# A change to a kernel

A Trainium2 kernel in raw Bass. Each change is traced through the code before it is run; then its result is given, and at the end why.

## The inputs

From the reference program:

~~~python
kernel_name = 'mk_early_fusion_d1_tok_img1024_r4_0a5bd6'
~~~

The reference program's inputs, by name, type and shape:

~~~text
x: float32 [32, 64, 256, 4]
txt: float32 [32, 128, 256]
L0_tok_Wq_w: float32 [64, 64]
L0_tok_Wq_b: float32 [64]
L0_tok_Wk_w: float32 [64, 64]
L0_tok_Wk_b: float32 [64]
L0_tok_Wv_w: float32 [64, 64]
L0_tok_Wv_b: float32 [64]
L0_tok_w_bias: float32 [256, 256]
L0_tok_out_w: float32 [256, 256]
L0_tok_out_b: float32 [256]
L0_tok_ln_g: float32 [256]
L0_tok_ln_b: float32 [256]
L0_tok_local_mask: bool [256, 256]
L0_attn_Wq: float32 [256, 256]
L0_attn_bq: float32 [256]
L0_attn_Wk: float32 [256, 256]
L0_attn_bk: float32 [256]
L0_attn_Wv: float32 [256, 256]
L0_attn_bv: float32 [256]
L0_attn_Wo: float32 [256, 256]
L0_attn_bo: float32 [256]
L0_attn_temperature: float32 []
L0_attn_landmark_idx: int32 [64]
L0_ffn_W1: float32 [256, 1024]
L0_ffn_b1: float32 [1024]
L0_ffn_A1: float32 [3, 256, 8]
L0_ffn_B1: float32 [3, 8, 1024]
L0_ffn_R1: float32 [256, 3]
L0_ffn_W2: float32 [1024, 256]
L0_ffn_b2: float32 [256]
L0_ffn_A2: float32 [3, 1024, 8]
L0_ffn_B2: float32 [3, 8, 256]
L0_ffn_R2: float32 [1024, 3]
~~~

## The kernel

This version passes the check below. Parts that the changes do not touch are left out, as marked.

~~~python
from contextlib import ExitStack
import concourse.bass as bass
import numpy as np
from concourse import mybir
ALU = mybir.AluOpType
# ... lines 6 to 11 stand in the diff
N = 32
C, L, HT = 64, 256, 4
M = C * HT
NT = 3
T = NT * P
HA, DA = 16, 16
NL = 64
R = DA + 1
F = 1024
FC = F // P
# ... lines 22 to 27 stand in the diff
REG = 1e-6
def constants(slots):
    hpc = P // slots
    chunks = HA // hpc
    p = np.arange(P)
    col = np.arange(P)
    bd = np.zeros((P, chunks // 2, P), np.float32)
# ... lines 35 to 41 left out
        self.s, self.pair, self.par = s, pair, par
class Signal:
    def __init__(self, sem, per=1):
        self.sem, self.per = sem, per
def wait(eng, signal, x, i=None, back=0):
    count = (x.s - back) * signal.per + (signal.per if i is None else i + 1)
    if isinstance(count, int) and count <= 0:
        return
    eng.wait_ge(signal.sem, count)
def wait_dma(eng, sems, x, back=0):
# ... lines 52 to 55 left out
def idle(block, *engines):
    for name in engines:
        {"tensor": block.tensor, "scalar": block.scalar, "gpsimd": block.gpsimd}[name](lambda eng: None)
def pipeline(eng, stages, peel=4):
    def turn(t, pair, u):
        for skew, step in stages:
            if isinstance(t, int) and not 0 <= t - skew < N:
                continue
            step(Sample(t - skew, pair + (u - skew) // 2, (u - skew) % 2))
    for t in range(peel):
        turn(t, t // 2, t % 2)
    with eng.Fori(peel // 2, N // 2) as pair:
        for u in range(2):
            turn(pair * 2 + u, pair, u)
    for t in range(N, N + peel - 2):
        turn(t, t // 2, t % 2)
class Ring:
    def __init__(self, order, free, banks):
        assert len(order) % NB == 0, len(order)
        self.order, self.free, self.banks = order, free, banks
        self.place = {job[:2]: n for n, job in enumerate(order)}
    def bank(self, stage, i=0):
        return self.banks[self.place[stage, i] % NB]
    def wait(self, eng, stage, i, x, waited=()):
        n = self.place[stage, i]
        own = self.order[n][2]
        turn, back = x.s + own, 0
        while True:
# ... lines 84 to 91 left out
            if before in waited and own - back - skew <= 0:
# ... lines 93 to 95 left out
def landmark_tables(nc, ins, slots, t):
    hpc = P // slots
    with ExitStack() as ctx, nc.Block() as block:
        def sb(name, shape, dt=F32):
            return ctx.enter_context(nc.sbuf_tensor(f"{name}_{slots}", shape, dt))
# ... lines 101 to 108 left out
        same = sb("same", [NL, 2, NL])
# ... lines 110 to 115 left out
        both = sb("both", [NL, 2])
        loaded = t.semaphore("tables_loaded")
        link_sem = t.semaphore("tables_step")
        product = t.semaphore("tables_product")
        loads = [(t.ident[:, :], ins["ident"]), (t.bd[:, :, :], ins[f"bd{slots}"]),
# ... lines 121 to 127 left out
        def _(sy):
            for dst, src in loads:
                sy.dma_start(dst, src).then_inc(loaded, 16)
        @block.vector
        def _(ve):
# ... lines 133 to 137 left out
            ve.wait_ge(loaded, 16 * len(loads))
# ... lines 139 to 152 left out
            ve.wait_ge(product, 1)
# ... lines 154 to 161 left out
            ve.wait_ge(product, 2)
# ... lines 163 to 172 left out
        def _(pe):
            pe.wait_ge(link_sem, known["first"])
            pe.matmul(t.banks[0][0:NL, 0:1], tri[:, 1, :], first[:, :], start=True, stop=True).then_inc(product, 1)
            pe.wait_ge(link_sem, known["all"])
            pe.matmul(t.banks[2][:, 0:2], spread[:, :, :].rearrange("p h k -> p (h k)"), both[:, :],
                      start=True, stop=True)
            for c in range(NT):
                mm = pe.matmul(t.banks[1][:, c * slots:(c + 1) * slots], hot[:, c * P:(c + 1) * P],
                               pick[:, 0:slots], start=True, stop=True, skip_group_check=True)
            mm.then_inc(product, 1)
def count_tokens(nc, ins, number):
    with ExitStack() as ctx, nc.Block() as block:
        def sb(name, shape, dt=F32):
            return ctx.enter_context(nc.sbuf_tensor(name, shape, dt))
# ... lines 187 to 190 left out
        same = sb("count_same", [1, NL, NL])
        earlier = sb("count_earlier", [1, NL])
# ... lines 193 to 198 left out
        def _(sy):
            sy.dma_start(idx[:, :], ins["idx"]).then_inc(loaded, 16)
            sy.dma_start(lower[:, :, :].rearrange("a i j -> a (i j)"), ins["lower"]).then_inc(loaded, 16)
        @block.vector
        def _(ve):
# ... lines 204 to 232 left out
    link(ve.scalar_tensor_tensor(out=gap, in0=gap, scalar=0.25, in1=gap, op0=ALU.mult, op1=ALU.mult))
# ... lines 234 to 237 left out
    for _ in range(3):
        link(ve.tensor_tensor(w, y, y, ALU.mult))
        link(ve.scalar_tensor_tensor(out=w, in0=w, scalar=-0.5, in1=v, op0=ALU.mult, op1=ALU.mult))
        link(ve.scalar_tensor_tensor(out=y, in0=w, scalar=1.5, in1=y, op0=ALU.add, op1=ALU.mult))
    ve.scalar_tensor_tensor(out=neg, in0=total, scalar=-0.5, in1=y, op0=ALU.mult, op1=ALU.mult)\
        .then_inc(made.sem, 1)
def systems_phase(nc, ins, t, slots, spill):
    hpc = P // slots
    CH = HA // hpc
    CPO = CH // 2
    TL = T + slots
    TB = max(1, CH * P // 512)
    TW = CH * P // TB
    ZB = 1 if slots == SMALL else 2
    CZ = CH // ZB
    sfx = f"_{slots}"
    with ExitStack() as ctx, nc.Block() as block:
        def sb(name, shape, dt=F32):
            return ctx.enter_context(nc.sbuf_tensor("a_" + name + sfx, shape, dt))
        def sem(name):
            return t.semaphore("a_" + name)
# ... lines 259 to 270 left out
        X = sb("x", [C + 1, 2, L, HT])
# ... lines 272 to 279 left out
        XN = sb("xn", [P, 2, NT, M])
        XT = sb("xt", [P, 2, TL])
        KT, KS = sb("kt", [P, 2, TL]), sb("ks", [P, 2, TL])
        QT, QS = sb("qt", [P, 2, T]), sb("qs", [P, 2, T])
        VA = sb("va", [P, 2, NT, HA, R])
        LL, LS = sb("ll", [P, CH, P]), sb("ls", [P, CH, P])
# ... lines 286 to 291 left out
        Z = sb("z", [P, 2, CH, R])
        W = sb("w", [P, 2, CH, slots])
        order = ([("kv", 0, 0), ("kv", 1, 0), ("q", 0, 0)] + [("t", i, 2) for i in range(NT * TB)]
# ... lines 295 to 299 left out
        ready = {s: Signal(sem("ready_" + s), n) for s, n in per.items()}
        free = {s: Signal(sem("free_" + s), n) for s, n in per.items()}
        ring = Ring(order, free, t.banks)
        weights = sem("weights")
        mask_ready = sem("mask_ready")
        ew_ready = sem("ew_ready")
        ones_set = sem("ones_set")
# ... lines 307 to 330 left out
        loads = [(wkv[:, :], ins["wkv"]), (wq[:, :], ins["wq_tok"]), (res[:, :, :], ins["res"]),
                 (ow[:, :, :], ins["ow"]), (ew[:, :, :], ins["w_bias"]), (mask8[:, :, :], ins["mask"]),
                 (ln_g[:, :], ins["ln_g"].broadcast_to([P, M])), (ln_b[:, :], ins["ln_b"].broadcast_to([P, M])),
                 (bv[:, :], ins["bv"].broadcast_to([P, M])), (ba["q"][:, :], ins["bq"]), (ba["k"][:, :], ins["bk"])]
# ... lines 335 to 369 left out
        def _(pe):
            def kv(i):
                def step(x):
                    wait_dma(pe, x_loaded, x)
                    ring.wait(pe, "kv", i, x)
                    o = ring.bank("kv", i)[:, :].rearrange("p (a n) -> p a n", a=2)
                    for h in range(HT):
                        mm = pe.matmul(o[:, :, h * C:(h + 1) * C], X[:, x.par, i * P:(i + 1) * P, h],
                                       wkv[:, :].rearrange("p (a n) -> p a n", a=2), start=True, stop=True,
                                       skip_group_check=True)
                    mm.then_inc(ready["kv"].sem, 1)
                return step
            def q(i):
                def step(x):
                    ring.wait(pe, "q", i, x)
                    for h in range(HT):
                        mm = pe.matmul(ring.bank("q")[(h % 2) * C:(h % 2 + 1) * C, (h // 2) * L:(h // 2 + 1) * L],
                                       wq[:, :], X[:, x.par, :, h], start=True, stop=True, skip_group_check=True)
                    mm.then_inc(ready["q"].sem, 1)
                return step
            def mix(stage, which):
                def step(x):
                    wait(pe, free["kv"] if which else ek_made, x)
                    ring.wait(pe, stage, 0, x)
                    for hp in range(2):
                        for sc in range(2):
                            mm = pe.matmul(ring.bank(stage)[:, hp * L:(hp + 1) * L],
                                           EK[:, x.par, sc, which, hp * P:(hp + 1) * P], ew[:, sc, :],
                                           start=(sc == 0), stop=(sc == 1), skip_group_check=True)
                    mm.then_inc(ready[stage].sem, 1)
# ... lines 400 to 414 left out
            def xt(i):
                def step(x):
                    wait(pe, xn_made, x)
                    ring.wait(pe, "xt", i, x)
                    o = ring.bank("xt", i)
                    for c in range(NT):
                        pe.transpose(o[:, c * P:(c + 1) * P], XN[:, x.par, c, i * P:(i + 1) * P], t.ident[:, :])
                    for c in range(NT):
                        mm = pe.matmul(o[:, T:T + P], XN[:, x.par, c, i * P:(i + 1) * P], t.gather[:, c, :],
                                       start=(c == 0), stop=(c == NT - 1), skip_group_check=True)
                    mm.then_inc(ready["xt"].sem, 1)
                return step
            def project(stage, i):
                w, width = (wa["k"], TL) if stage == "ak" else (wa["q"], T)
                def step(x):
                    wait(pe, free["xt"], x)
                    ring.wait(pe, stage, i, x, ("xt",))
                    for kc in range(2):
                        mm = pe.matmul(ring.bank(stage, i)[:, 0:width], w[:, kc, i * P:(i + 1) * P],
                                       XT[:, kc, 0:width], start=(kc == 0), stop=(kc == 1))
                    mm.then_inc(ready[stage].sem, 1)
                return step
            def v(i):
                def step(x):
                    ring.wait(pe, "v", i, x)
                    for kc in range(2):
                        mm = pe.matmul(ring.bank("v", i)[:, 0:M], XT[:, kc, i * P:(i + 1) * P], wa["v"][:, kc, :],
                                       start=(kc == 0), stop=(kc == 1))
                    mm.then_inc(ready["v"].sem, 1)
                return step
            def ln(i):
                def step(x):
                    wait(pe, ls_made, x)
                    ring.wait(pe, "ln", i, x)
                    for c in range(CH):
                        mm = pe.matmul(ring.bank("ln")[:, c:c + 1], LS[:, c, :], t.ones[:, :], start=True,
                                       stop=True, skip_group_check=True)
                    mm.then_inc(ready["ln"].sem, 1)
                return step
            def distance(stage, i):
                src, sq, width, made = (KT, KS, TL, "ak") if stage == "ck" else (QT, QS, T, "aq")
                def step(x):
                    wait(pe, free[made], x)
                    wait(pe, ll_made, x)
                    ring.wait(pe, stage, i, x, (made,))
                    o = ring.bank(stage, i)[:, 0:width]
                    pe.matmul(o, LL[:, i, :], src[:, i // CPO, 0:width], start=True, stop=False)
                    pe.matmul(o, t.bd[:, i % CPO, :], sq[:, i // CPO, 0:width], start=False, stop=True)\
                        .then_inc(ready[stage].sem, 1)
                return step
            def turned(i):
                c, b = i // TB, i % TB
                def step(x):
                    wait(pe, pk_made, x)
                    ring.wait(pe, "t", i, x)
                    for n in range(TW // P):
                        mm = pe.transpose(ring.bank("t", i)[:, n * P:(n + 1) * P],
                                          PK[:, x.par, b * (TW // P) + n, c * P:(c + 1) * P], t.ident[:, :])
                    mm.then_inc(ready["t"].sem, 1)
                return step
            def z(i):
                def step(x):
# ... lines 477 to 479 left out
                    for n in range(CZ):
                        c = i * CZ + n
                        for k in range(NT):
                            mm = pe.matmul(ring.bank("z", i)[:, n * hpc * R:(n + 1) * hpc * R],
# ... lines 484 to 496 left out
        def _(act):
# ... lines 498 to 523 left out
            def take_xt(x):
                for i in range(2):
                    wait(act, ready["xt"], x, i)
                    wait(act, ready["v"], x, back=1)
                    act.activation(XT[:, i, :], ring.bank("xt", i)[:, 0:TL], ACT.Copy).then_inc(free["xt"].sem, 1)
# ... lines 529 to 548 left out
            def take_ln(x):
                wait(act, ready["ln"], x)
                wait(act, free["cq"], x, back=1)
                act.activation(LN[:, :], ring.bank("ln")[:, 0:CH], ACT.Copy).then_inc(free["ln"].sem, 1)
# ... lines 553 to 567 left out
        def _(po):
            po.memset(VA[:, :, :, :, DA:R], 1.0).then_inc(ones_set, 1)
            po.wait_ge(weights, 16 * len(loads))
            def affine(x):
                wait(po, free["h"], x)
                wait(po, xn_made, x, back=2)
                wait_dma(po, h_stored, x, back=2)
                po.tensor_tensor(H[:, x.par, 0:2, :], H0[:, :, :], ln_g[:, :].unsqueeze(1).broadcast_to([P, 2, M]),
                                 ALU.mult).then_inc(hg_made.sem, 1)
                wait(po, hg_made, x)
                wait_dma(po, txt_loaded, x)
                po.tensor_tensor(H[:, x.par, 0:2, :], H[:, x.par, 0:2, :],
                                 ln_b[:, :].unsqueeze(1).broadcast_to([P, 2, M]), ALU.add).then_inc(h_made.sem, 1)
            def system(x):
                wait(po, pk_made, x)
                wait_dma(po, w_stored, x, back=2)
# ... lines 584 to 586 left out
                wait(po, w0_made, x)
                po.tensor_tensor(W[:, x.par, :, :], W[:, x.par, :, :],
                                 t.regd[:, :].unsqueeze(1).broadcast_to([P, CH, slots]), ALU.add).then_inc(w_made.sem, 1)
            pipeline(po, [(0, affine), (1, system)])
        @block.vector
        def _(ve):
            ve.wait_ge(weights, 16 * len(loads))
            ve.tensor_copy(maskf[:, :, :], mask8[:, :, :].bitcast(U8)).then_inc(mask_ready, 1)
            ve.wait_ge(mask_ready, 1)
            ve.tensor_tensor(maskf[:, :, :], maskf[:, :, :], ew[:, :, :], ALU.mult).then_inc(mask_ready, 1)
            ve.wait_ge(ones_set, 1)
            def v_exp_k(x):
                for i in range(2):
                    wait(ve, ek_made, x, i)
                    wait(ve, ready["num"], x, back=2)
                    ve.tensor_tensor(EK[:, x.par, i, 1, :], EK[:, x.par, i, 0, :], ring.bank("kv", i)[:, M:2 * M],
                                     ALU.mult).then_inc(free["kv"].sem, 1)
            def y(x):
# ... lines 605 to 607 left out
                ve.scalar_tensor_tensor(out=DE[:, :, :], in0=EQ[:, x.par, :, :], scalar=1.0,
                                        in1=ring.bank("den")[:, :].rearrange("p (a l) -> p a l", a=2),
                                        op0=ALU.add, op1=ALU.mult).then_inc(free["den"].sem, 1)
# ... lines 611 to 632 left out
            def landmarks(x):
# ... lines 634 to 636 left out
                for i in range(CH):
                    ve.scalar_tensor_tensor(
# ... lines 639 to 641 left out
                        op0=ALU.mult, op1=ALU.mult).then_inc(ll_made.sem, 1)
# ... lines 643 to 669 left out
            def right_sides(x):
                for i in range(ZB):
# ... lines 672 to 676 left out
                    ve.tensor_tensor(ZM[:, :, :, :],
                                     ring.bank("z", i)[:, 0:CZ * hpc * R].rearrange("p (c h r) -> p c h r", c=CZ, h=hpc),
                                     t.bz[:, :, :].unsqueeze(1).broadcast_to([P, CZ, hpc, R]), ALU.mult)\
# ... lines 680 to 682 left out
                    own = Z[:, x.par, i * CZ:(i + 1) * CZ, :]
                    ve.tensor_reduce(own, ZM[:, :, :, :].rearrange("p c h r -> p c r h"), AX_X, ALU.add)\
                        .then_inc(zr_made.sem, 1)
                    wait(ve, zr_made, x, i)
# ... lines 687 to 693 stand in the diff
    sfx = f"_{slots}"
    with ExitStack() as ctx, nc.Block() as block:
        def sb(name, shape, dt=F32):
            return ctx.enter_context(nc.sbuf_tensor("s_" + name + sfx, shape, dt))
        def sem(name):
            return t.semaphore("s_" + name)
        A = sb("a", [P, GB, rows, slots])
# ... lines 701 to 704 left out
        PR = sb("pr", [P, GB, rows, slots]) if slots == SMALL else \
            sb("pr", [P, GB, (rows + 1) * (rows + 1) // 4])
        RD = sb("rd", [P, GB, rows])
        loaded = sem("loaded")
# ... lines 709 to 715 stand in the diff
        y_sys = spill.y.rearrange("(g p k) r -> p g (k r)", p=P, k=slots)
        @block.sync
        def _(sy):
            def batch(turn, first=False):
# ... lines 720 to 723 left out
                             w_sys[:, bass.ds(turn * GB, GB), :]).then_inc(loaded, 16)
                sy.dma_start(ZL[:, :, :, :].rearrange("p g k r -> p g (k r)"),
                             z_sys[:, bass.ds(turn * GB, GB), :]).then_inc(loaded, 16)
# ... lines 727 to 737 stand in the diff
                n = [0]
                def link(instruction):
                    n[0] += 1
# ... lines 741 to 743 left out
                link(ve.tensor_copy(A[:, :, slots:rows, :], ZL[:, :, :, :].rearrange("p g k r -> p g r k")))
# ... lines 745 to 779 left out
def output_phase(nc, ins, out, t, slots, spill):
    hpc = P // slots
    CH = HA // hpc
    sfx = f"_{slots}"
    with ExitStack() as ctx, nc.Block() as block:
        def sb(name, shape, dt=F32):
# ... lines 786 to 819 stand in the diff
        free = {s: Signal(sem("free_" + s), n) for s, n in per.items()}
        ring = Ring(order, free, t.banks)
        weights = sem("weights")
        ones_set = sem("ones_set")
# ... lines 824 to 827 left out
        yy_made = Signal(sem("yy_made"), 1)
        hb_made = Signal(sem("hb_made"), 1)
        norm_made = Signal(sem("norm_made"), 2 * NT)
# ... lines 831 to 843 stand in the diff
                sy.dma_start(dst, src).then_inc(weights, 16)
            def load(x):
                wait(sy, ready["o"], x, back=2)
                sy.dma_start(PQ[:, x.par, :, :].rearrange("p c m -> p (c m)"),
                             spill.pq[bass.ds(x.s, 1)].rearrange("n p k -> p (n k)")).then_inc(pq_loaded[x.par], 16)
                wait(sy, yy_made, x, back=2)
                sy.dma_start(YL[:, x.par, :, :],
                             spill.y[bass.ds(x.s * (HA * slots), HA * slots), :].rearrange("(q p) r -> p q r", p=P))\
                    .then_inc(y_loaded[x.par], 16)
                wait(sy, free["w"], x, back=2)
                sy.dma_start(H[:, x.par, :, :].rearrange("p c m -> p (c m)"),
                             spill.h[bass.ds(x.s, 1)].rearrange("n p k -> p (n k)")).then_inc(h_loaded[x.par], 16)
# ... lines 856 to 863 left out
        def _(pe):
            def o(i):
                def step(x):
                    wait_dma(pe, pq_loaded, x)
                    wait(pe, yy_made, x)
                    ring.wait(pe, "o", i, x)
                    for c in range(CH):
                        mm = pe.matmul(ring.bank("o", i)[:, c * hpc * R:(c + 1) * hpc * R],
                                       PQ[:, x.par, c, i * P:(i + 1) * P],
                                       YY[:, x.par, c, :, :].rearrange("p h r -> p (h r)"), start=True, stop=True,
                                       skip_group_check=True)
                    mm.then_inc(ready["o"].sem, 1)
                return step
            def turn(stage, i, src, made):
                def step(x):
                    wait(pe, made, x)
                    ring.wait(pe, stage, i, x)
                    for c in range(NT):
                        mm = pe.transpose(ring.bank(stage, i)[:, c * P:(c + 1) * P], src[:, c, i * P:(i + 1) * P],
                                          t.ident[:, :])
                    mm.then_inc(ready[stage].sem, 1)
                return step
            def w(i):
# ... lines 887 to 895 stand in the diff
                def step(x):
                    wait(pe, free["xt"], x)
                    ring.wait(pe, "r", i, x, ("xt",))
# ... lines 899 to 905 stand in the diff
            def g(n):
                stage = ("g1", "g2")[n]
                def step(x):
# ... lines 909 to 949 stand in the diff
            pipeline(pe, stages)
        @block.scalar
        def _(act):
            act.wait_ge(weights, 16 * len(loads))
            def take_g(n):
# ... lines 955 to 979 stand in the diff
                wait(act, ready["xt"], x, back=1)
                for i in range(NT):
                    act.activation(XN[:, i, :], H2[:, x.par, i, :], ACT.Identity, bias=RS[:, 1, i:i + 1],
                                   scale=RS[:, 0, i:i + 1]).then_inc(xn_made.sem, 1)
            def exp(n):
                def step(x):
                    b = gate_buffers[n]
                    wait(act, logits[n], x)
# ... lines 988 to 999 stand in the diff
                wait(po, ready["o"], x, back=2)
                po.tensor_tensor(YY[:, x.par, :, :, :], YL[:, x.par, :, :].unsqueeze(2).broadcast_to([P, CH, hpc, R]),
                                 t.bz[:, :, :].unsqueeze(1).broadcast_to([P, CH, hpc, R]), ALU.mult)\
                    .then_inc(yy_made.sem, 1)
            def add_bias(x):
                wait_dma(po, h_loaded, x)
                po.tensor_tensor(H[:, x.par, :, :], H[:, x.par, :, :], bo[:, :].unsqueeze(1).broadcast_to([P, NT, M]),
                                 ALU.add).then_inc(hb_made.sem, 1)
            pipeline(po, [(0, spread), (0, add_bias)])
# ... lines 1009 to 1015 stand in the diff
                    b = ring.bank("o", i)[:, 0:HA * R].rearrange("p (h r) -> p h r", h=HA)
                    ve.tensor_scalar(NM[:, i, :], b[:, :, DA], 1e-10, None, ALU.max).then_inc(norm_made.sem, 1)
                    wait(ve, norm_made, x, 2 * i)
                    ve.reciprocal(NR[:, i, :], NM[:, i, :]).then_inc(norm_made.sem, 1)
                    wait(ve, norm_made, x, 2 * i + 1)
                    wait(ve, ready["ot"], x, back=1)
                    ve.tensor_tensor(O[:, i, :].rearrange("p (h d) -> p h d", h=HA), b[:, :, 0:DA],
                                     NR[:, i, :].unsqueeze(2).broadcast_to([P, HA, DA]), ALU.mult)\
                        .then_inc(free["o"].sem, 1)
                return step
            def finish(x):
                for i in range(NT):
                    wait(ve, lora_added, x, i)
# ... lines 1029 to 1040 stand in the diff
                wait(ve, free["y"], x, back=2)
                for i in range(NT):
                    wait(ve, ready["w"], x, i)
                    ve.tensor_tensor(H2[:, x.par, i, :], H[:, x.par, i, :], ring.bank("w", i)[:, 0:M], ALU.add)\
# ... lines 1045 to 1051 left out
            def shift(n):
                def step(x):
                    b = gate_buffers[n]
                    wait(ve, exps[n], x, back=1)
                    if n == 0:
# ... lines 1057 to 1060 left out
                        ve.tensor_tensor(b["d"][:, :, :], p, b["mx"][:, :].unsqueeze(2).broadcast_to([P, NT, E]),
                                         ALU.subtract).then_inc(logits[n].sem, 1)
# ... lines 1063 to 1071 left out
            def gate(n):
                def step(x):
                    b = gate_buffers[n]
# ... lines 1075 to 1077 left out
                    ve.reciprocal(b["rec"][:, :], b["sum"][:, :]).then_inc(gates[n].sem, 1)
                    wait(ve, gates[n], x, 1)
                    ve.scalar_tensor_tensor(out=b["gate"][:, :, :], in0=b["e"][:, :, :], scalar=1.0 / RK,
                                            in1=b["rec"][:, :].unsqueeze(2).broadcast_to([P, NT, E]),
# ... lines 1082 to 1103 stand in the diff
class Spill:
    pass
def computation(nc, ins, out, banks, semaphore, slots):
    hpc = P // slots
    CH = HA // hpc
    with ExitStack() as ctx:
        def sb(name, shape):
            return ctx.enter_context(nc.sbuf_tensor(f"{name}_{slots}", shape, F32))
        t, spill = Tables(banks, semaphore), Spill()
        t.ident = sb("ident", [P, P])
# ... lines 1114 to 1121 left out
        spill.h = nc.dram_tensor(f"h_spill_{slots}", (N, P, NT * M), F32, kind="Internal").ap()
        spill.pq = nc.dram_tensor(f"pq_spill_{slots}", (N, P, CH * T), F32, kind="Internal").ap()
        spill.w = nc.dram_tensor(f"w_spill_{slots}", (N * HA * slots, slots), F32, kind="Internal").ap()
        spill.z = nc.dram_tensor(f"z_spill_{slots}", (N * HA * slots, R), F32, kind="Internal").ap()
# ... lines 1126 to 1132 stand in the diff
        banks = [ctx.enter_context(nc.psum_tensor(f"bank{i}", [P, 512], F32)) for i in range(NB)]
        number = ctx.enter_context(nc.sbuf_tensor("number", [1, 1], I32))
        count_tokens(nc, ins, number)
        semaphores = {}
        def semaphore(name):
            if name not in semaphores:
                semaphores[name] = ctx.enter_context(nc.semaphore(name))
            return semaphores[name]
        tokens = nc.values_load(number[0:1, 0:1], min_val=1, max_val=NL)
        with nc.If(tokens <= SMALL):
            computation(nc, ins, out, banks, semaphore, SMALL)
        with nc.Else():
            computation(nc, ins, out, banks, semaphore, NL)
def kernel(x, txt, L0_tok_Wq_w, L0_tok_Wq_b, L0_tok_Wk_w, L0_tok_Wk_b, L0_tok_Wv_w, L0_tok_Wv_b, L0_tok_w_bias,
# ... lines 1147 to 1153 left out
    def rows(w):
        w = a(w)
        return w.reshape(w.shape[0] // P, P, w.shape[1]).transpose(1, 0, 2)
    def experts(w):
        w = a(w)
        return w.transpose(1, 0, 2).reshape(w.shape[1], -1)
    one = np.ones((1, L * HT), np.float32)
    res = np.zeros((C + 1, HT, P), np.float32)
    for h in range(HT):
        own = slice(h % 2 * C, (h % 2 + 1) * C)
        res[:C, h, own], res[C, h, own] = np.eye(C), a(L0_tok_out_b)[h * C:(h + 1) * C]
    low = np.tril(np.ones((NL, NL), np.float32), -1)
    arrays = {
        "x": a(x).reshape(N, C, L * HT),
        "txt": a(txt),
        "wkv": np.concatenate([np.concatenate([a(L0_tok_Wk_w).T, a(L0_tok_Wv_w).T], 1),
                               np.concatenate([a(L0_tok_Wk_b), a(L0_tok_Wv_b)])[None]], 0),
        "wq_tok": np.concatenate([a(L0_tok_Wq_w).T, a(L0_tok_Wq_b)[None]], 0),
        "res": res,
        "ow": rows(L0_tok_out_w),
        "w_bias": rows(a(L0_tok_w_bias).T),
        "mask": rows(a(L0_tok_local_mask).T).copy().view(np.int32),
        "ln_g": a(L0_tok_ln_g)[None], "ln_b": a(L0_tok_ln_b)[None], "one_row": one,
        "wa_q": rows(a(L0_attn_Wq).T), "wa_k": rows(a(L0_attn_Wk).T), "wa_v": rows(a(L0_attn_Wv).T),
        "bq": a(L0_attn_bq).reshape(2, P).T, "bk": a(L0_attn_bk).reshape(2, P).T, "bv": a(L0_attn_bv)[None],
# ... lines 1179 to 1187 stand in the diff
    for slots in (SMALL, NL):
        arrays[f"bd{slots}"], arrays[f"bz{slots}"], arrays[f"diag{slots}"] = constants(slots)
    nc = _bacc.Bacc("TRN2", target_bir_lowering=False, num_devices=1)
    ins = {}
    feeds = {}
    for name, array in arrays.items():
        array = np.ascontiguousarray(array)
        feeds[f"in_{name}"] = array
        ins[name] = nc.dram_tensor(f"in_{name}", array.shape, mybir.dt.from_np(array.dtype), kind="ExternalInput").ap()
# ... lines 1197 to 1199 left out
~~~

## The check

Each version is built for the chip and then run in the instruction-level simulator with its race detector on. The run must end, and the outputs must be finite and agree with the reference within bounds. A version can fail by a data race, a semaphore race, a deadlock, NaN or inf, wrong values, a read of memory that it has not written, or a refusal by the build. The simulator fills memory that was never written with NaN and refuses most reads of bytes that still belong to an earlier tile. The race detector takes semaphore waits and drains, with what follows from them, as order. Queue order serves between TensorE's matmuls and transposes, except in the row-tile case below; on another engine it does not order a compute instruction's write after an earlier compute instruction's read, whatever the distance. It also counts as data races, when nothing orders them, two engines on one PSUM bank and 32-partition quadrant, reads included; two matmuls from different row tiles of one tiling mode into one bank and quadrant; and two Pool instructions in which different Q7 cores both read or both write the same 16 partitions, the cores being counted from each operand's start partition. A wait on an engine's compute instruction covers its earlier compute instructions. Most reads of SBUF or PSUM bytes last written under another tensor's name are refused, padding included.

## Change 1, to the kernel above

~~~diff
--- before.py
+++ after.py
@@ -6,6 +6,7 @@
 ACT = mybir.ActivationFunctionType
 F32 = mybir.dt.float32
 I32 = mybir.dt.int32
+FR = mybir.dt.float32r
 U8 = mybir.dt.uint8
 AX_X = mybir.AxisListType.X
 P = 128
@@ -22,6 +23,8 @@
 E, RK = 3, 8
 ER = E * RK
 GATED = ER + E
+GE = GATED + GATED % 2
+G3 = 32
 NB = 8
 SMALL = 16
 EPS = 1e-5
@@ -687,7 +690,12 @@
                     ve.tensor_scalar(own, own, t.reg[:, 1:2], None, ALU.mult).then_inc(z_made.sem, 1)
             pipeline(ve, [(0, v_exp_k), (2, take_turned), (0, y), (2, right_sides), (1, landmarks), (0, stats1),
                           (1, take_v), (1, clamp), (0, stats2)])
-def solve_phase(nc, t, slots, spill):
+def product(pe, out, operands, start, stop):
+    passes = [(a[:, u], b[:, v]) for a, b in operands for u, v in ((0, 0), (0, 1), (1, 0))]
+    for n, (a, b) in enumerate(passes):
+        mm = pe.matmul(out, a, b, start=start and n == 0, stop=stop and n == len(passes) - 1)
+    return mm
+def solve_phase(nc, ins, t, slots, spill):
     GB = N * HA // P if slots == SMALL else 1
     TURNS = N * HA // P // GB
     rows = slots + R
@@ -709,7 +717,18 @@
         moved = sem("moved")
         stored = sem("stored")
         link_sem = sem("step")
-        idle(block, "tensor", "scalar", "gpsimd")
+        idle(block, "tensor")
+        wo = sb("wo", [P, 2, M])
+        w1 = sb("w1", [P, 2, F])
+        w2 = sb("w2", [P, FC, M + GE])
+        lora_b = sb("lora_b", [3 * G3, F + M])
+        weights = sem("weights")
+        high = sem("high")
+        low_made = sem("low_made")
+        loads = [(w1[:, :, :], ins["w1"]), (w2[:, :, :], ins["w2"]), (wo[:, :, :], ins["wo"]),
+                 (lora_b[:, :], ins["lora_b"])]
+        splits = [(w1[:, :, :], t.w1[:, 0, :, :], t.w1[:, 1, :, :]), (w2[:, :, :], t.w2[:, 0, :, :], t.w2[:, 1, :, :]),
+                  (wo[:, :, :], t.wo[:, 0, :, :], t.wo[:, 1, :, :])]
         STEPS = 9 * slots - 6
         w_sys = spill.w.rearrange("(g p k) j -> p g (k j)", p=P, k=slots)
         z_sys = spill.z.rearrange("(g p k) r -> p g (k r)", p=P, k=slots)
@@ -727,11 +746,28 @@
                 sy.wait_ge(moved, turn + 1)
                 sy.dma_start(y_sys[:, bass.ds(turn * GB, GB), :],
                              YO[:, :, :, :].rearrange("p g k r -> p g (k r)")).then_inc(stored, 16)
+            for dst, src in loads:
+                sy.dma_start(dst, src).then_inc(weights, 16)
             batch(0, first=True)
             if TURNS > 1:
                 with sy.Fori(1, TURNS) as turn:
                     batch(turn)
             sy.wait_ge(stored, TURNS * 16)
+        @block.scalar
+        def _(act):
+            act.wait_ge(weights, 16 * len(loads))
+            for whole, hi, lo in splits:
+                act.activation(hi, whole, ACT.Copy).then_inc(high, 1)
+            act.activation(t.lora_b[:, :], lora_b[:, :], ACT.Copy).then_inc(high, 1)
+        @block.gpsimd
+        def _(po):
+            for n, (whole, hi, lo) in enumerate(splits):
+                po.wait_ge(high, n + 1)
+                po.tensor_tensor(lo, whole, hi, ALU.subtract).then_inc(low_made, 1)
+                po.wait_ge(low_made, n + 1)
+            po.wait_ge(high, len(splits) + 1)
+            low = slice(G3, 2 * G3)
+            po.tensor_tensor(t.lora_b[low, :], lora_b[low, :], t.lora_b[low, :], ALU.subtract)
         @block.vector
         def _(ve):
             def batch(turn):
@@ -786,34 +822,31 @@
             return ctx.enter_context(nc.sbuf_tensor("b_" + name + sfx, shape, dt))
         def sem(name):
             return t.semaphore("b_" + name)
-        wo = sb("wo", [P, 2, M])
+        wo, w1, w2, lo_b = t.wo, t.w1, t.w2, t.lora_b
         bo = sb("bo", [P, M])
-        w1 = sb("w1", [P, 2, F])
         r1 = sb("r1", [P, 2, P])
-        b1 = sb("b1", [ER + 1, F])
-        w2 = sb("w2", [P, FC, M + GATED])
-        b2 = sb("b2", [ER + 1, M])
         PQ = sb("pq", [P, 2, CH, T])
         YL = sb("yl", [P, 2, CH, R])
         YY = sb("yy", [P, 2, CH, hpc, R])
         NM = sb("nm", [P, NT, HA])
         NR = sb("nr", [P, NT, HA])
         O = sb("o", [P, NT, M])
-        OT = sb("ot", [P, 2, T])
+        OT = sb("ot", [P, 2, 2, T], FR)
         H = sb("h", [P, 2, NT, M])
         H2 = sb("h2", [P, 2, NT, M])
         ST, RS = sb("st", [P, NT, 6]), sb("rs", [P, 6, NT])
         XN = sb("xn", [P, NT, M])
-        XT = sb("xt", [P, 2, 2, T])
-        HID = sb("hid", [P, 2, FC, T])
+        XF = sb("xf", [P, 2, T])
+        XT = sb("xt", [P, 2, 2, 2, T], FR)
+        HID = sb("hid", [P, 2, 2, FC, T], FR)
         gate_buffers = [{n: sb(f"{n}{i}", shape) for n, shape in
                          (("mx", [P, NT]), ("d", [P, NT, E]), ("e", [P, NT, E]), ("sum", [P, NT]),
-                          ("rec", [P, NT]), ("gate", [P, NT, E]), ("zg", [P, NT, ER + 1]))} for i in range(2)]
-        ZT = [sb(f"zt{i}", [ER + 1, T]) for i in range(2)]
+                          ("rec", [P, NT]), ("gate", [P, NT, E]), ("zg", [P, NT, 3, G3]))} for i in range(2)]
+        ZT = [sb(f"zt{i}", [3 * G3, T], FR) for i in range(2)]
         OUT = sb("out", [P, 2, NT, M])
-        order = [("o", 0, 0), ("g2", 0, 2), ("o", 1, 0), ("o", 2, 0), ("even", 0, 1), ("odd", 0, 1),
-                 ("ot", 0, 0), ("ot", 1, 0), ("even", 1, 1), ("odd", 1, 1), ("w", 0, 0), ("w", 1, 0), ("w", 2, 0),
-                 ("even", 2, 1), ("odd", 2, 1), ("even", 3, 1), ("xt", 0, 0), ("xt", 1, 0), ("odd", 3, 1),
+        order = [("o", 0, 0), ("g2", 0, 2), ("o", 1, 0), ("o", 2, 0), ("hid", 0, 1), ("hid", 1, 1),
+                 ("ot", 0, 0), ("ot", 1, 0), ("hid", 2, 1), ("hid", 3, 1), ("w", 0, 0), ("w", 1, 0), ("w", 2, 0),
+                 ("hid", 4, 1), ("hid", 5, 1), ("hid", 6, 1), ("xt", 0, 0), ("xt", 1, 0), ("hid", 7, 1),
                  ("r", 0, 0), ("y", 0, 1), ("y", 1, 1), ("y", 2, 1), ("g1", 0, 0)]
         per = {stage: sum(1 for job in order if job[0] == stage) for stage, _, _ in order}
         ready = {s: Signal(sem("ready_" + s), n) for s, n in per.items()}
@@ -831,13 +864,17 @@
         stat = Signal(sem("stat"), NT)
         rs_made = Signal(sem("rs_made"), RSQRT_STEPS)
         xn_made = Signal(sem("xn_made"), NT)
+        ot_high = Signal(sem("ot_high"), 2)
+        xf_made = Signal(sem("xf_made"), 2)
+        xt_high = Signal(sem("xt_high"), 2)
+        hid_high = Signal(sem("hid_high"), FC)
+        zt_high = [Signal(sem(f"zt_high{i}"), 1) for i in range(2)]
         lora_added = Signal(sem("lora_added"), NT)
         logits = [Signal(sem("logits0"), 2), Signal(sem("logits1"), 2 * NT)]
         exps = [Signal(sem(f"exps{i}"), 1) for i in range(2)]
         gates = [Signal(sem(f"gates{i}"), 3) for i in range(2)]
         gated = [free["r"], Signal(sem("gated1"), NT)]
-        loads = [(wo[:, :, :], ins["wo"]), (bo[:, :], ins["bo"].broadcast_to([P, M])), (w1[:, :, :], ins["w1"]),
-                 (r1[:, :, :], ins["r1"]), (b1[:, :], ins["b1"]), (w2[:, :, :], ins["w2"]), (b2[:, :], ins["b2"])]
+        loads = [(bo[:, :], ins["bo"].broadcast_to([P, M])), (r1[:, :, :], ins["r1"])]
         @block.sync
         def _(sy):
             for dst, src in loads:
@@ -887,9 +924,8 @@
                 def step(x):
                     wait(pe, free["ot"], x)
                     ring.wait(pe, "w", i, x, ("ot",))
-                    for kc in range(2):
-                        mm = pe.matmul(ring.bank("w", i)[:, 0:M], OT[:, kc, i * P:(i + 1) * P], wo[:, kc, :],
-                                       start=(kc == 0), stop=(kc == 1))
+                    mm = product(pe, ring.bank("w", i)[:, 0:M],
+                                 [(OT[:, :, kc, i * P:(i + 1) * P], wo[:, :, kc, :]) for kc in range(2)], True, True)
                     mm.then_inc(ready["w"].sem, 1)
                 return step
             def r(i):
@@ -899,7 +935,7 @@
                     for c in range(NT):
                         for kc in range(2):
                             mm = pe.matmul(ring.bank("r")[:, c * P:(c + 1) * P],
-                                           XT[:, x.par, kc, c * P:(c + 1) * P], r1[:, kc, :],
+                                           XF[:, kc, c * P:(c + 1) * P], r1[:, kc, :],
                                            start=(kc == 0), stop=(kc == 1), skip_group_check=True)
                     mm.then_inc(ready["r"].sem, 1)
                 return step
@@ -909,41 +945,38 @@
                     wait(pe, gated[n], x)
                     ring.wait(pe, stage, 0, x)
                     for c in range(NT):
-                        mm = pe.transpose(ring.bank(stage)[0:ER + 1, c * P:(c + 1) * P],
-                                          gate_buffers[n]["zg"][:, c, :], t.ident[:, :])
+                        mm = pe.matmul(ring.bank(stage)[0:3 * G3, c * P:(c + 1) * P],
+                                       gate_buffers[n]["zg"][:, c, :, :].rearrange("p u g -> p (u g)"),
+                                       t.ident[:, :], start=True, stop=True, skip_group_check=True)
                     mm.then_inc(ready[stage].sem, 1)
                 return step
-            def hid(stage, i):
-                f = 2 * i + (stage == "odd")
+            def hid(i):
                 def step(x):
                     wait(pe, free["xt"], x)
-                    ring.wait(pe, stage, i, x, ("xt",))
-                    o = ring.bank(stage, i)[:, 0:T]
-                    for kc in range(2):
-                        pe.matmul(o, w1[:, kc, f * P:(f + 1) * P], XT[:, x.par, kc, :], start=(kc == 0), stop=False)
+                    ring.wait(pe, "hid", i, x, ("xt",))
+                    own = slice(i * P, (i + 1) * P)
+                    product(pe, ring.bank("hid", i)[:, 0:T],
+                            [(w1[:, :, kc, own], XT[:, x.par, :, kc, :]) for kc in range(2)], True, False)
                     wait(pe, free["g1"], x)
-                    pe.matmul(o, b1[:, f * P:(f + 1) * P], ZT[0][:, :], start=False, stop=True)\
-                        .then_inc(ready[stage].sem, 1)
+                    pe.matmul(ring.bank("hid", i)[:, 0:T], lo_b[:, own], ZT[0][:, :], start=False, stop=True)\
+                        .then_inc(ready["hid"].sem, 1)
                 return step
             def y(i):
                 def step(x):
-                    wait(pe, free["even"], x)
-                    wait(pe, free["odd"], x)
-                    ring.wait(pe, "y", i, x, ("odd", "even",))
-                    for f in range(FC):
-                        mm = pe.matmul(ring.bank("y", i)[:, 0:M + GATED], HID[:, x.par, f, i * P:(i + 1) * P],
-                                       w2[:, f, :], start=(f == 0), stop=(f == FC - 1))
-                    mm.then_inc(ready["y"].sem, 1)
+                    wait(pe, free["hid"], x)
+                    ring.wait(pe, "y", i, x, ("hid",))
+                    product(pe, ring.bank("y", i)[:, 0:M + GE],
+                            [(HID[:, x.par, :, f, i * P:(i + 1) * P], w2[:, :, f, :]) for f in range(FC)],
+                            True, True).then_inc(ready["y"].sem, 1)
                 return step
             def lora(x):
                 wait(pe, free["g2"], x)
                 for i in range(NT):
-                    pe.matmul(ring.bank("y", i)[:, 0:M], ZT[1][:, i * P:(i + 1) * P], b2[:, :], start=False,
+                    pe.matmul(ring.bank("y", i)[:, 0:M], ZT[1][:, i * P:(i + 1) * P], lo_b[:, F:F + M], start=False,
                               stop=True, skip_group_check=True).then_inc(lora_added.sem, 1)
             step_of = {"o": o, "ot": lambda i: turn("ot", i, O, free["o"]), "w": w,
                        "xt": lambda i: turn("xt", i, XN, xn_made), "r": r, "y": y,
-                       "g1": lambda i: g(0), "g2": lambda i: g(1),
-                       "even": lambda i: hid("even", i), "odd": lambda i: hid("odd", i)}
+                       "g1": lambda i: g(0), "g2": lambda i: g(1), "hid": hid}
             stages = [(skew, step_of[stage](i)) for stage, i, skew in order]
             stages.insert(4, (2, lora))
             pe.wait_ge(weights, 16 * len(loads))
@@ -955,25 +988,29 @@
                 def step(x):
                     stage = ("g1", "g2")[n]
                     wait(act, ready[stage], x)
-                    wait(act, (ready["odd"], lora_added)[n], x, back=1)
-                    act.activation(ZT[n][:, :], ring.bank(stage)[0:ER + 1, 0:T], ACT.Copy).then_inc(free[stage].sem, 1)
+                    wait(act, (ready["hid"], lora_added)[n], x, back=1)
+                    act.activation(ZT[n][:, :], ring.bank(stage)[0:3 * G3, 0:T], ACT.Copy).then_inc(zt_high[n].sem, 1)
                 return step
             def take_ot(x):
                 for i in range(2):
                     wait(act, ready["ot"], x, i)
                     wait(act, ready["w"], x, back=1)
-                    act.activation(OT[:, i, :], ring.bank("ot", i)[:, 0:T], ACT.Copy).then_inc(free["ot"].sem, 1)
+                    act.activation(OT[:, 0, i, :], ring.bank("ot", i)[:, 0:T], ACT.Copy).then_inc(ot_high.sem, 1)
             def take_xt(x):
                 for i in range(2):
                     wait(act, ready["xt"], x, i)
-                    wait(act, ready["odd"], x, back=2)
-                    act.activation(XT[:, x.par, i, :], ring.bank("xt", i)[:, 0:T], ACT.Copy).then_inc(free["xt"].sem, 1)
+                    wait(act, ready["hid"], x, back=2)
+                    act.activation(XT[:, x.par, 0, i, :], ring.bank("xt", i)[:, 0:T], ACT.Copy)\
+                        .then_inc(xt_high.sem, 1)
+                for i in range(2):
+                    wait(act, ready["r"], x, back=1)
+                    act.activation(XF[:, i, :], ring.bank("xt", i)[:, 0:T], ACT.Copy).then_inc(xf_made.sem, 1)
             def relu(i):
                 def step(x):
-                    wait(act, ready["even"], x, i)
+                    wait(act, ready["hid"], x, i)
                     wait(act, ready["y"], x, back=2)
-                    act.activation(HID[:, x.par, 2 * i, :], ring.bank("even", i)[:, 0:T], ACT.Relu)\
-                        .then_inc(free["even"].sem, 1)
+                    act.activation(HID[:, x.par, 0, i, :], ring.bank("hid", i)[:, 0:T], ACT.Relu)\
+                        .then_inc(hid_high.sem, 1)
                 return step
             def norm(x):
                 wait(act, rs_made, x)
@@ -988,12 +1025,14 @@
                     wait(act, gates[n], x, 2, back=1)
                     act.activation(b["e"][:, :, :], b["d"][:, :, :], ACT.Exp).then_inc(exps[n].sem, 1)
                 return step
-            pipeline(act, [(2, take_g(1)), (1, relu(0)), (0, take_ot), (1, relu(1)), (1, relu(2)), (0, norm),
-                           (1, relu(3)), (0, take_xt), (0, exp(0)), (1, exp(1)), (0, take_g(0))])
+            pipeline(act, [(2, take_g(1)), (1, relu(0)), (1, relu(1)), (0, take_ot), (1, relu(2)), (1, relu(3)),
+                           (1, relu(4)), (0, norm), (1, relu(5)), (1, relu(6)), (0, take_xt), (1, relu(7)),
+                           (0, exp(0)), (1, exp(1)), (0, take_g(0))])
         @block.gpsimd
         def _(po):
             for n in range(2):
-                po.memset(gate_buffers[n]["zg"][:, :, ER:ER + 1], 1.0).then_inc(ones_set, 1)
+                po.memset(gate_buffers[n]["zg"][:, :, :, ER + 1:G3], 0.0).then_inc(ones_set, 1)
+                po.memset(gate_buffers[n]["zg"][:, :, :, ER:ER + 1], 1.0).then_inc(ones_set, 1)
             po.wait_ge(weights, 16 * len(loads))
             def spread(x):
                 wait_dma(po, y_loaded, x)
@@ -1009,7 +1048,7 @@
         @block.vector
         def _(ve):
             ve.wait_ge(weights, 16 * len(loads))
-            ve.wait_ge(ones_set, 2)
+            ve.wait_ge(ones_set, 4)
             def divide(i):
                 def step(x):
                     wait(ve, ready["o"], x, i)
@@ -1029,12 +1068,33 @@
                     wait_dma(ve, out_stored, x, back=2)
                     ve.tensor_tensor(OUT[:, x.par, i, :], H2[:, x.par, i, :], ring.bank("y", i)[:, 0:M], ALU.add)\
                         .then_inc(free["y"].sem, 1)
-            def relu(i):
-                def step(x):
-                    wait(ve, ready["odd"], x, i)
+            def low_hid(i):
+                def step(x):
+                    wait(ve, hid_high, x, i)
                     wait(ve, ready["y"], x, back=2)
-                    ve.tensor_scalar(HID[:, x.par, 2 * i + 1, :], ring.bank("odd", i)[:, 0:T], 0.0, None, ALU.max)\
-                        .then_inc(free["odd"].sem, 1)
+                    ve.scalar_tensor_tensor(out=HID[:, x.par, 1, i, :], in0=ring.bank("hid", i)[:, 0:T], scalar=0.0,
+                                            in1=HID[:, x.par, 0, i, :], op0=ALU.max, op1=ALU.subtract)\
+                        .then_inc(free["hid"].sem, 1)
+                return step
+            def low_ot(x):
+                for i in range(2):
+                    wait(ve, ot_high, x, i)
+                    wait(ve, ready["w"], x, back=1)
+                    ve.tensor_tensor(OT[:, 1, i, :], ring.bank("ot", i)[:, 0:T], OT[:, 0, i, :], ALU.subtract)\
+                        .then_inc(free["ot"].sem, 1)
+            def low_xt(x):
+                for i in range(2):
+                    wait(ve, xf_made, x, i)
+                    wait(ve, xt_high, x, i)
+                    wait(ve, ready["hid"], x, back=2)
+                    ve.tensor_tensor(XT[:, x.par, 1, i, :], ring.bank("xt", i)[:, 0:T], XT[:, x.par, 0, i, :],
+                                     ALU.subtract).then_inc(free["xt"].sem, 1)
+            def low_zt(n):
+                def step(x):
+                    stage = ("g1", "g2")[n]
+                    wait(ve, zt_high[n], x)
+                    ve.tensor_tensor(ZT[n][2 * G3:3 * G3, :], ring.bank(stage)[2 * G3:3 * G3, 0:T],
+                                     ZT[n][2 * G3:3 * G3, :], ALU.subtract).then_inc(free[stage].sem, 1)
                 return step
             def residual(x):
                 wait(ve, hb_made, x)
@@ -1082,22 +1142,19 @@
                                             op0=ALU.mult, op1=ALU.mult).then_inc(gates[n].sem, 1)
                     wait(ve, gates[n], x, 2)
                     wait(ve, ready[("g1", "g2")[n]], x, back=1)
-                    if n == 0:
-                        p = ring.bank("r")[:, 0:NT * P].rearrange("p (c g) -> p c g", c=NT)[:, :, 0:ER]
-                        zg = ve.tensor_tensor(b["zg"][:, :, 0:ER].rearrange("p c (e r) -> p c e r", e=E),
-                                              p.rearrange("p c (e r) -> p c e r", e=E),
-                                              b["gate"][:, :, :].unsqueeze(3).broadcast_to([P, NT, E, RK]), ALU.mult)
-                        zg.then_inc(free["r"].sem, 1)
-                        return
                     for i in range(NT):
-                        zg = ve.tensor_tensor(b["zg"][:, i, 0:ER].rearrange("p (e r) -> p e r", e=E),
-                                              ring.bank("y", i)[:, M:M + ER].rearrange("p (e r) -> p e r", e=E),
-                                              b["gate"][:, i, :].unsqueeze(2).broadcast_to([P, E, RK]), ALU.mult)
-                        zg.then_inc(gated[n].sem, 1)
-                return step
-            pipeline(ve, [(0, divide(0)), (0, divide(1)), (0, divide(2)), (2, finish), (1, relu(0)), (1, relu(1)),
-                          (0, residual), (1, relu(2)), (1, relu(3)), (0, shift(0)), (0, gate(0)),
-                          (1, shift(1)), (1, gate(1))])
+                        p = ring.bank("r")[:, i * P:i * P + ER] if n == 0 else ring.bank("y", i)[:, M:M + ER]
+                        zg = ve.tensor_tensor(
+                            b["zg"][:, i, :, 0:ER].rearrange("p u (e r) -> p u e r", e=E),
+                            p.rearrange("p (e r) -> p e r", e=E).unsqueeze(1).broadcast_to([P, 3, E, RK]),
+                            b["gate"][:, i, :].unsqueeze(1).unsqueeze(3).broadcast_to([P, 3, E, RK]), ALU.mult)
+                        if n or i == NT - 1:
+                            zg.then_inc(gated[n].sem, 1)
+                return step
+            pipeline(ve, [(0, divide(0)), (2, low_zt(1)), (0, divide(1)), (0, divide(2)), (2, finish),
+                          (1, low_hid(0)), (1, low_hid(1)), (0, low_ot), (1, low_hid(2)), (1, low_hid(3)),
+                          (0, residual), (1, low_hid(4)), (1, low_hid(5)), (1, low_hid(6)), (0, low_xt),
+                          (1, low_hid(7)), (0, shift(0)), (0, gate(0)), (1, shift(1)), (1, gate(1)), (0, low_zt(0))])
 class Tables:
     def __init__(self, banks, semaphore):
         self.banks, self.semaphore = banks, semaphore
@@ -1126,7 +1183,13 @@
         spill.y = nc.dram_tensor(f"y_spill_{slots}", (N * HA * slots, R), F32, kind="Internal").ap()
         landmark_tables(nc, ins, slots, t)
         systems_phase(nc, ins, t, slots, spill)
-        solve_phase(nc, t, slots, spill)
+        def parts(name, shape):
+            return ctx.enter_context(nc.sbuf_tensor(f"{name}_{slots}", shape, FR))
+        t.wo = parts("wo", [P, 2, 2, M])
+        t.w1 = parts("w1", [P, 2, 2, F])
+        t.w2 = parts("w2", [P, 2, FC, M + GE])
+        t.lora_b = parts("lora_b", [3 * G3, F + M])
+        solve_phase(nc, ins, t, slots, spill)
         output_phase(nc, ins, out, t, slots, spill)
 def build(nc, ins, out):
     with ExitStack() as ctx:
@@ -1179,9 +1242,11 @@
         "wo": rows(a(L0_attn_Wo).T), "bo": a(L0_attn_bo)[None],
         "temperature": a(L0_attn_temperature).reshape(1, 1), "idx": a(L0_attn_landmark_idx).reshape(1, NL),
         "w1": rows(L0_ffn_W1), "r1": rows(np.concatenate([experts(L0_ffn_A1), a(L0_ffn_R1), np.zeros((M, P - GATED), np.float32)], 1)),
-        "b1": np.concatenate([a(L0_ffn_B1).reshape(ER, F), a(L0_ffn_b1)[None]], 0),
-        "w2": rows(np.concatenate([a(L0_ffn_W2), experts(L0_ffn_A2), a(L0_ffn_R2)], 1)),
-        "b2": np.concatenate([a(L0_ffn_B2).reshape(ER, M), a(L0_ffn_b2)[None]], 0),
+        "w2": rows(np.concatenate([a(L0_ffn_W2), experts(L0_ffn_A2), a(L0_ffn_R2),
+                                   np.zeros((F, GE - GATED), np.float32)], 1)),
+        "lora_b": np.tile(np.concatenate([np.concatenate([a(L0_ffn_B1).reshape(ER, F), a(L0_ffn_B2).reshape(ER, M)], 1),
+                                          np.concatenate([a(L0_ffn_b1), a(L0_ffn_b2)])[None],
+                                          np.zeros((G3 - ER - 1, F + M), np.float32)], 0), (3, 1)),
         "ident": np.eye(P, dtype=np.float32), "tri": np.stack([low, low.T], 1),
         "iota": np.arange(T, dtype=np.float32)[None], "lower": low.reshape(1, NL * NL),
     }
~~~

### Trace

1. The diff, in order.
 - Adds `FR`, `GE` = 27 + 1 = 28, `G3` = 32, and a helper `product` that issues three FR matmuls per operand pair.
 - Solve phase: four loads, three splits into high and low parts, and a low part for rows 32..63 of `lora_b`. Semaphores are `weights`, `high`, `low_made`.
 - Output phase buffers: `OT`, `XT` and `HID` become FR with a part axis, and `ZT` becomes FR with 3 × 32 rows. `XF` is new, and `zg` is [P,3,3,32].
 - Ring order: `even`/`odd` become `hid` 0..7.
 - New signals: `ot_high`, `xf_made`, `xt_high`, `hid_high`, `zt_high`.
 - PE: `w`, `hid` and `y` use `product`; `r` reads `XF`; `g` is a matmul against `ident`.
 - ACT writes the high parts, DVE the low ones, and the stage lists are reordered.
 - Pool memsets go from two to four, with `ones_set` waited at 4.
 - `gate` writes three copies. Four FR tables stay allocated across solve and output. The input arrays are repacked.

2. Split of the weights. Sync issues four DMAs, each +16 on `weights`; ACT waits for 64, the full count. ACT raises `high` to 1, 2, 3, 4. Pool waits for `high` >= n+1 before reading `hi`, then for `low_made` >= n+1 after each subtract. Last, it waits for `high` >= 4 and subtracts over rows 32..63. Is that last instruction a clash of Q7 cores? Its operands start at partition 32, so core 0 takes partitions that core 2 served in the earlier full-height subtracts. `po.wait_ge(low_made, 3)` stands between them, and the Trainium skill's GPSIMD page says such a completion wait is what orders the cores. Closed.

3. Last Pool subtract has no increment. Its result `t.lora_b` is first read in the next block by `hid`. The printed code shows the end of `nc.Block()` between them; the block's exit code is not printed. Its phases also reuse freed SBUF under new names across that boundary, but this does not prove the exit drain. No printed line shows a conflict, and a small uncertainty stays.

4. Algebra of the LoRA term. `ZT` rows 0..31 and 32..63 hold high(z); rows 64..95 become z - high(z). `t.lora_b` rows hold high(b), low(b), high(b). The sum is hi·hi + hi·lo + lo·hi, the same three terms as `product`. Rows 25..31 of each group are zero through the memset `ER + 1:G3`, row 24 is 1.0, and rows 0..23 come from `gate`. All 96 columns of `zg` are therefore written before `g`: DVE waits `ones_set` >= 4 and PE waits `gated`. The host array is 3 × 32 = 96 rows by 1024 + 256 = 1280 columns; `own` and `F:F + M` index it correctly.

5. Ring places, by hand: o0 0, g2 1, o1 2, o2 3, hid0 4, hid1 5, ot0 6, ot1 7, hid2 0, hid3 1, w0 2, w1 3, w2 4, hid4 5, hid5 6, hid6 7, xt0 0, xt1 1, hid7 2, r 3, y0 4, y1 5, y2 6, g1 7. That is 24 jobs, a multiple of 8. Each bank's successor must wait for the last reader. For `hid`, `ot`, `xt`, `g1` and `g2` the free signal is now raised by DVE after it waited for ACT's high signal, and for `xt` also for `xf_made`, so it covers both readers.

6. ACT against DVE on one bank. `take_xt` issues high0, high1, xf0, xf1. DVE waits `xf_made` for i before reading bank xt i. When DVE reads bank 0, ACT may be reading bank 1, which is another bank. `low_hid` waits `hid_high` i, `low_ot` waits `ot_high` i, and `low_zt` waits `zt_high`. No two readers meet in a bank.

7. Overwriting of SBUF. `XF` has one buffer: ACT waits `ready["r"]`, back=1, and `r` is its only reader. `r` waits `free["xt"]` = 2, which follows both `xf_made` counts. `XT` has two parities and waits `ready["hid"]` back=2, all eight. `HID` waits `ready["y"]` back=2 on both writers. `OT` waits `ready["w"]` back=1. `ZT[0]` waits `ready["hid"]` back=1; those matmuls waited `free["g1"]`, hence the earlier DVE write also. `ZT[1]` does likewise through `lora_added`.

8. Could queues lock? Middle turn t: PE runs o0(t), g2(t-2), o1, o2, lora(t-2), hid0(t-1), hid1, ot0, ot1, hid2, hid3, w, hid4.. hid6, xt, hid7, r, y(t-1), g1(t). DVE does divide(0), then `low_zt(1)`, which needs g2 and ACT's first stage; neither needs divide(1). lora then follows and `finish` frees y0..y2, before hid0 takes bank 4. ACT's relu(4) stands before `norm`: hid4 comes after w2 on PE and needs bank 5 from hid1, freed by `low_hid(1)`. hid5 takes bank 6 after `low_ot`. xt waits `norm`, which waits only `residual`'s chain; DVE reaches that before `low_hid(4)`. hid7 needs w0 freed by `residual`. At the end gate(0) needs r, shift(1) needs y, and `low_zt(0)` needs g1 and ACT's last stage, all reached. At t = 0 the skewed stages are skipped; in the final turns t = 32, 33 only skews 1 and 2 remain, and their inputs exist. No cycle.

9. Counts. `free["r"]` has per = 1 and is raised only at i = 2, the last of three DVE writes; a wait covers the earlier ones. `gated[1]` rises once per i, NT = 3. `hid_high` counts 8, matching `FC`. `lora_added` stays 3.

10. Accumulation. y starts on its first pass; between y(t-1) and lora the PE touches banks 7, 0, 1, 2, 3 only, so the bits in banks 4..6 survive and start=False adds. The PSUM page of the Trainium skill confines a start's clearing to its own bank. `hid` ends with a K = 96 matmul starting at partition 0 in the same queue.

11. Shapes and operands. y width is 256 + 28 = 284 <= 512. `zg` output is [P,3,3,8], three free dims; the inputs use zero steps. Each DVE low instruction has one PSUM input. Pool's new operands are all SBUF. `low_zt` starts at partition 64 on every operand.

12. Space at 64 slots: `HID` 49,152, `XT` 12,288, `PQ` 24,576, other output buffers roughly 45,000, persistent FR tables 43,776, small tables a few thousand. That is about 180,000 against roughly 212,992. Solve adds 24,448 of staging beside `A` of 20,736; far below.

13. Weighing. No certain fault was found. The riskiest new access is DVE's read of the xt banks beside ACT's two reads, closed by `wait(ve, xf_made, x, i)`. Next is the unsignalled Pool subtract, which leans on the block boundary. Three-term splitting keeps the values near fp32. The forecast is a pass, with residual doubt about the builder's float32r rules and that boundary.

Verdict before the run: it passes the check (chance of passing: 77 in 100).

### Result

The version passed the check.

## Why change 1 passed

A near version failed with a data race:

~~~text
RaceCondition: Serialization hazard (Pool instruction with Q7 core 2 reading SBUF partitions 32-47 then Pool instruction with Q7 core 0 reading SBUF partitions 32-47): the earlier instruction is Pool instruction #137 and engine Pool is only synchronized with Pool instructions through #134 when the current instruction issues; two Q7 cores both reading, or both writing, the same 16 SBUF partitions at the same time can corrupt data and hang the Pool engine (seen on trn2 hardware). Make the Pool engine wait for the earlier instruction's completion before it issues the current one.
Earlier instruction:
[cut]
~~~

From that version to this one:

~~~diff
--- before.py
+++ after.py
@@ -694,6 +694,5 @@
     passes = [(a[:, u], b[:, v]) for a, b in operands for u, v in ((0, 0), (0, 1), (1, 0))]
     for n, (a, b) in enumerate(passes):
-        mm = pe.matmul(out, a, b, start=start and n == 0, stop=stop and n == len(passes) - 1,
-                       skip_group_check=True)
+        mm = pe.matmul(out, a, b, start=start and n == 0, stop=stop and n == len(passes) - 1)
     return mm
 def solve_phase(nc, ins, t, slots, spill):
@@ -726,4 +725,5 @@
         weights = sem("weights")
         high = sem("high")
+        low_made = sem("low_made")
         loads = [(w1[:, :, :], ins["w1"]), (w2[:, :, :], ins["w2"]), (wo[:, :, :], ins["wo"]),
                  (lora_b[:, :], ins["lora_b"])]
@@ -764,5 +764,6 @@
             for n, (whole, hi, lo) in enumerate(splits):
                 po.wait_ge(high, n + 1)
-                po.tensor_tensor(lo, whole, hi, ALU.subtract)
+                po.tensor_tensor(lo, whole, hi, ALU.subtract).then_inc(low_made, 1)
+                po.wait_ge(low_made, n + 1)
             po.wait_ge(high, len(splits) + 1)
             low = slice(G3, 2 * G3)
@@ -1151,6 +1152,6 @@
                             zg.then_inc(gated[n].sem, 1)
                 return step
-            pipeline(ve, [(0, divide(0)), (2, low_zt(1)), (0, divide(1)), (0, divide(2)), (1, low_hid(0)),
-                          (1, low_hid(1)), (2, finish), (0, low_ot), (1, low_hid(2)), (1, low_hid(3)),
+            pipeline(ve, [(0, divide(0)), (2, low_zt(1)), (0, divide(1)), (0, divide(2)), (2, finish),
+                          (1, low_hid(0)), (1, low_hid(1)), (0, low_ot), (1, low_hid(2)), (1, low_hid(3)),
                           (0, residual), (1, low_hid(4)), (1, low_hid(5)), (1, low_hid(6)), (0, low_xt),
                           (1, low_hid(7)), (0, shift(0)), (0, gate(0)), (1, shift(1)), (1, gate(1)), (0, low_zt(0))])
~~~

The easiest place to break is the end of the new Pool work in the solve phase. The three `po.tensor_tensor(lo, whole, hi, ALU.subtract)` start at partition 0, so core 2 serves partitions 32 to 47. The last subtract takes `low = slice(G3, 2 * G3)`, so its operands start at partition 32 and core 0 serves partitions 32 to 47.

The passing version puts `.then_inc(low_made, 1)` on each split and then `po.wait_ge(low_made, n + 1)`. The last value, 3, completes before the partition-32 subtract issues. The near version has neither. It waits only on `high`, which ACT raises and which says nothing about Pool's own subtracts.

The message names core 2 and then core 0, both reading partitions 32-47, with Pool known complete only through #134. The pair is likely the last split (#137) and the `lora_b` subtract. The rule comes from the message. The Trainium skill's GPSIMD page adds that consecutive Pool instructions are no barrier between cores and that a completion wait is.

A second tight place is the order on the Vector engine: `(2, finish)` stands before `(1, low_hid(0))`. `hid` 0 takes bank 4, which `y` 0 held, and `finish` raises `free["y"]`. Part of `Ring.wait` is left out, so that link is likely.

On a chip. No chip run of this version is shown, and a pass in the simulator leaves that open.

The trace in hindsight. The forecast was right. Step 2 decided it: it set core 0 against core 2 and closed the question with the wait for `low_made` at 3.

Step 8 is false in "waits only `residual`'s chain": `norm` also has `wait(act, ready["xt"], x, back=1)`. That wait is for the previous sample, so no cycle follows.

Step 13 ranked the `xt` bank reads as riskiest; the near version's run points to the Pool subtract that step 2 had closed.

Step 3 rested on block exit code that is not printed. Step 8's bank waits rest on partly left-out lines of `Ring.wait`. The pass settles, for the checker, the doubts on the block boundary and the float32r rules.

To carry over. When a change adds Pool instructions whose operands start at different partitions, map each Q7 core from its start partition and look for a wait on Pool's own completion, or a drain, between two in which different cores both read or both write the same 16 partitions; a wait on an engine that feeds them and has not itself waited for the earlier Pool instruction does not serve.
